# A change to a kernel

A Trainium2 kernel in Tile. Each change is traced through the code before it is run; then its result is given, and at the end why.

## The inputs

From the reference program:

~~~python
kernel_name = 'mk_sandwich_d1_jaxref_r4_d23767'
_drawn_inputs = setup_inputs
def setup_inputs(seed: int=0):
    np.random.seed(seed)
    _w = jnp.asarray
    def _L0_attn_setup():
        import jax, jax.numpy as jnp
        import numpy as np
        def log_g(x):
            return jnp.where(x >= 0, jnp.log(jax.nn.relu(x) + 0.5), -jax.nn.softplus(-x))
        key = jax.random.key(seed)
        k1, k2, k3 = jax.random.split(key, 3)
        B, S, D = (4, 1024, 512)
        D_INNER = int(D * 1.5)
        x = jax.random.normal(k1, (B, S, D), dtype=jnp.float32)
        w_hg = jax.random.normal(k2, (D, 2 * D_INNER), dtype=jnp.float32) * D ** (-0.5)
        w_out = jax.random.normal(k3, (D_INNER, D), dtype=jnp.float32) * D_INNER ** (-0.5)
        return {'x': x, 'w_hg': w_hg, 'w_out': w_out}
    _L0_attn_in = _L0_attn_setup()
    def _L0_ffn_setup():
        import jax, jax.numpy as jnp
        import numpy as np
        NUM_EXPERTS = 8
        TOP_K = 2
        EMB = 512
        MLP = 1024
        B, S = (4, 256)
        key = jax.random.key(seed)
        ks = jax.random.split(key, 5)
        scale_x = 1.0
        return {'x': jax.random.normal(ks[0], (B, S, EMB), dtype=jnp.float32), 'gate_kernel': jax.random.normal(ks[1], (EMB, NUM_EXPERTS), dtype=jnp.float32) / np.sqrt(EMB), 'w0_kernel': jax.random.normal(ks[2], (NUM_EXPERTS, EMB, MLP), dtype=jnp.float32) / np.sqrt(EMB), 'w1_kernel': jax.random.normal(ks[3], (NUM_EXPERTS, EMB, MLP), dtype=jnp.float32) / np.sqrt(EMB), 'wo_kernel': jax.random.normal(ks[4], (NUM_EXPERTS, MLP, EMB), dtype=jnp.float32) / np.sqrt(MLP)}
    _L0_ffn_in = _L0_ffn_setup()
    _d = {'L0_attn_x': _L0_attn_in['x'], 'L0_attn_w_hg': _L0_attn_in['w_hg'], 'L0_attn_w_out': _L0_attn_in['w_out'], 'L0_ffn_gate_kernel': _L0_ffn_in['gate_kernel'], 'L0_ffn_w0_kernel': _L0_ffn_in['w0_kernel'], 'L0_ffn_w1_kernel': _L0_ffn_in['w1_kernel'], 'L0_ffn_wo_kernel': _L0_ffn_in['wo_kernel']}
    _x0 = _d['L0_attn_x']
    _d['L0_attn_x'] = jax.random.normal(jax.random.fold_in(jax.random.key(seed), 1), (2, 1024, 512), dtype=_x0.dtype)
    del _x0
    return _d
def setup_inputs(seed=0):
    import zlib
    import numpy as np
    out = dict(_drawn_inputs(seed))
    spreads = {}
    factors = {}
    for name, (base, spread) in spreads.items():
        noise = np.random.default_rng([zlib.crc32(name.encode()), seed]).standard_normal(out[name].shape)
        drawn = base * np.exp(spread * noise) if base else spread * noise
        out[name] = jnp.asarray(drawn.astype(out[name].dtype))
    for name, factor in factors.items():
        out[name] = (out[name] * factor).astype(out[name].dtype)
    return out
~~~

## The kernel

This version passes the check below.

~~~python
import concourse.bass as bass
from concourse import mybir
from concourse._compat import with_exitstack
from concourse.bass import ts
F32 = mybir.dt.float32
I32 = mybir.dt.int32
U32 = mybir.dt.uint32
AF = mybir.ActivationFunctionType
ALU = mybir.AluOpType
AX = mybir.AxisListType
ET = mybir.EngineType
P = 128
EPS = 1e-5
class Op:
    __slots__ = (
        "eng", "call", "deps", "ns", "item", "lane", "count", "needed", "tick", "prio", "at", "done", "known",
        "waits", "left", "users", "batch", "load", "quiet", "columns", "follows",
    )
class Program:
    ENGINES = {"PE": "tensor", "ACT": "scalar", "DVE": "vector", "POOL": "gpsimd", "SP": "sync"}
    def __init__(self, nc):
        self.nc = nc
        self.ops = []
        self.places = {}
        self.log = {}
        self.lanes = {}
        self.item = None
    def sbuf(self, name, shape, at, dtype=F32):
        t = self.nc.alloc_sbuf_tensor_at(name, list(shape), dtype, offset=at).ap()
        size = 4
        for s in shape[1:]:
            size *= s
        self.places[t.tensor.name] = ("sbuf", at, size)
        return t
    def bank(self, name, i):
        t = self.nc.alloc_psum_tensor(name, [P, 512], F32).ap()
        self.places[t.tensor.name] = ("psum", i * 2048, 2048)
        return t
    def region(self, x):
        if not hasattr(x, "tensor"):
            return (x, 0, 1, 0, 1)
        space, at, size = self.places[x.tensor.name]
        per = size // 4
        dims = list(x.ap)
        p0, lo = divmod(x.offset, per)
        span = 1 + sum(step * (n - 1) for step, n in dims[1:])
        return (space, p0, p0 + dims[0][1], at + 4 * lo, at + 4 * (lo + span))
    def add(self, eng, call, reads, writes, ns, lane=None, batch=None, load=0, quiet=False, columns=0, after=(), follows=()):
        o = Op()
        o.eng, o.call, o.ns, o.lane, o.batch, o.load = eng, call, ns, lane, batch, load
        o.item = self.item if eng == "PE" else None
        o.columns = columns
        o.quiet = quiet
        o.prio, o.needed, o.tick, o.count = len(self.ops), False, None, None
        o.deps = {d.prio: d for d in after}
        o.follows = follows
        for x, is_write in [(x, False) for x in reads] + [(x, True) for x in writes]:
            r = self.region(x)
            kept = []
            for a in self.log.setdefault(r[0], []):
                ra, wa, oa = a
                if (is_write or wa) and ra[1] < r[2] and r[1] < ra[2] and ra[3] < r[4] and r[3] < ra[4]:
                    if oa is not o:
                        o.deps[oa.prio] = oa
                    if is_write and r[1] <= ra[1] and ra[2] <= r[2] and r[3] <= ra[3] and ra[4] <= r[4]:
                        continue
                if eng == "PE" and oa.eng == "PE" and r == ra and is_write == wa:
                    continue
                kept.append(a)
            kept.append((r, is_write, o))
            self.log[r[0]] = kept
        if lane is not None:
            state = self.lanes.setdefault(lane, [None, 0, None, []])
            if batch is None or state[2] != batch:
                for d in state[3]:
                    o.deps[d.prio] = d
                state[2], state[3] = batch, []
            state[1] += 1
            state[3].append(o)
            o.batch = state[3]
        self.ops.append(o)
        return o
    def __getattr__(self, eng):
        if eng not in self.ENGINES:
            raise AttributeError(eng)
        return Recorder(self, eng)
    def schedule(self):
        ops = self.ops
        for o in ops:
            for d in list(o.deps.values()):
                if d.lane is not None and d.batch is not o.batch:
                    o.deps.update((x.prio, x) for x in d.batch)
            assert all(p < o.prio for p in o.deps)
        for o in ops:
            o.left, o.users, o.at = len(o.deps) + len(o.follows), [], None
        for o in ops:
            for d in [*o.deps.values(), *o.follows]:
                d.users.append(o)
        ready = {e: [] for e in self.ENGINES}
        free = {e: 0.0 for e in self.ENGINES}
        inside = {e: None for e in self.ENGINES}
        queue = {e: [o for o in ops if o.eng == e] for e in self.ENGINES}
        head = {e: 0 for e in self.ENGINES}
        order = {e: [] for e in self.ENGINES}
        dma_free, total = 0.0, 0
        def release(o):
            o.at = max([d.done for d in o.deps.values()], default=0.0)
            ready[o.eng].append(o)
        for o in ops:
            if not o.left:
                release(o)
        while total < len(ops):
            best = None
            for e, rs in ready.items():
                if e == "PE":
                    if head[e] == len(queue[e]):
                        continue
                    c = queue[e][head[e]]
                    if c.at is None:
                        continue
                    c = (max(free[e], c.at), c.prio, c)
                else:
                    c = min(((max(free[e], r.at), r.prio, r) for r in rs), default=None, key=lambda c: c[:2])
                    if c is None:
                        continue
                if best is None or c[:2] < best[:2]:
                    best = c
            start, _, o = best
            e = o.eng
            ready[e].remove(o)
            head[e] += 1
            free[e] = start + o.ns
            if o.lane is None:
                o.done = start + o.ns + 60
            else:
                dma_free = max(dma_free, start) + o.load
                o.done = dma_free + 2000
            order[e].append(o)
            total += 1
            for u in o.users:
                u.left -= 1
                if not u.left:
                    release(u)
        return order
    def place(self, order):
        streams = self.ops
        position = {}
        for e, os_ in order.items():
            for i, o in enumerate(os_):
                position[o.prio] = i
        heads, sequence = {e: 0 for e in order}, []
        seen = set()
        while len(sequence) < len(streams):
            moved = False
            for e, os_ in order.items():
                while heads[e] < len(os_) and all(d in seen for d in os_[heads[e]].deps):
                    o = os_[heads[e]]
                    seen.add(o.prio)
                    sequence.append(o)
                    heads[e] += 1
                    moved = True
            assert moved, "the streams wait for each other"
        lane_counts = {}
        for o in streams:
            if o.lane is not None:
                lane_counts[o.lane] = lane_counts.get(o.lane, 0) + 16
                o.count = lane_counts[o.lane]
        last = {e: {} for e in order}
        for o in sequence:
            known = dict(last[o.eng])
            o.waits = {}
            for d in sorted(o.deps.values(), key=lambda d: -d.prio):
                if d.lane is not None:
                    key, value, tell = ("dma", d.lane), max(x.count for x in d.batch), d.batch
                elif d.eng == o.eng and (d.eng == "PE" or d.quiet):
                    continue
                else:
                    key, value, tell = ("eng", d.eng), position[d.prio], [d]
                if known.get(key, -1) >= value:
                    continue
                o.waits[key] = value
                if d.lane is None:
                    d.needed = True
                for x in tell:
                    for k, v in x.known.items():
                        known[k] = max(known.get(k, -1), v)
                known[key] = value
            last[o.eng] = known
            o.known = dict(known)
            if o.lane is None:
                o.known[("eng", o.eng)] = max(o.known.get(("eng", o.eng), -1), position[o.prio])
        for os_ in order.values():
            count = 0
            for o in os_:
                if o.lane is None:
                    count += o.needed
                    o.count = count
    def emit(self):
        nc = self.nc
        order = self.schedule()
        self.place(order)
        sems = {e: nc.alloc_semaphore(f"s_{e}") for e in order}
        for i, lane in enumerate(self.lanes):
            self.lanes[lane][0] = nc.alloc_semaphore(f"d_{i}")
        def waits(o):
            for (kind, name), value in o.waits.items():
                if kind == "dma":
                    yield self.lanes[name][0], value
                else:
                    yield sems[name], order[name][value].count
        def one(eng, o, *args):
            for s, v in waits(o):
                eng.wait_ge(s, v)
            i = o.call(eng, *args[: o.columns])
            if o.lane is not None:
                i.then_inc(self.lanes[o.lane][0], 16)
            elif o.needed:
                i.then_inc(sems[o.eng], 1)
        for e, os_ in order.items():
            eng = getattr(nc, self.ENGINES[e])
            i = 0
            while i < len(os_):
                item = os_[i].item
                if item is None:
                    one(eng, os_[i])
                    i += 1
                    continue
                k = i
                while k < len(os_) and os_[k].item is item:
                    k += 1
                for arm in eng.Switch(item.values["PE"], len(item.sizes), hint=item.label):
                    for o in os_[i:k]:
                        one(eng, o, item.sizes[arm])
                i = k
        for lane, (s, n, _, _) in self.lanes.items():
            nc.sync.wait_ge(s, 16 * n)
class Recorder:
    def __init__(self, program, eng):
        self.program, self.eng = program, eng
    def __getattr__(self, name):
        program, eng = self.program, self.eng
        def record(*args, ns=None, **kw):
            aps = [a for a in (*args, *kw.values()) if hasattr(a, "tensor")]
            out, ins = aps[0], aps[1:]
            if name == "matmul" and not kw["start"]:
                ins = [*ins, out]
            size = 1
            for s in (aps[1] if name == "bn_stats" else out).shape[1:]:
                size *= s
            if ns is None:
                ns = {"PE": 20 + 1.68 * size, "ACT": 180 + 0.83 * size, "DVE": 120 + 1.1 * size}.get(eng, 200 + 2 * size)
                if name == "tensor_tensor_scan":
                    ns = 180 + 2.1 * size
            return program.add(eng, lambda e: getattr(e, name)(*args, **kw), ins, [out], ns)
        return record
class Item:
    def __init__(self, slot, sizes):
        self.slot, self.sizes, self.values, self.label = slot, sizes, {}, f"item{slot}"
def mingru_then_moe(nc, x, w_hg, w_out, w_gate, w0, w1, wo, out):
    B, S, D = x.shape
    DI = w_out.shape[0]
    E = w_gate.shape[1]
    M = w0.shape[2]
    T = B * S
    CH = 512
    NB = T // CH
    BPS = S // CH
    NT = CH // P
    TT = T // P
    KD = D // P
    KE = DI // P
    KM = M // P
    W = 512
    REG = T + W
    STEP = 32
    NS = W // STEP
    LEAST_A = 2 * (T - CH) // E
    LEAST_Z = 2 * CH // E
    NR = (2 * T - LEAST_A - LEAST_Z + E * (W - 1)) // W
    NI = NR + 2
    MORE = NR - (2 * T - 2 * W) // W
    NQ = 4
    A = W // 32
    g = Program(nc)
    xf = x.rearrange("b s d -> (b s) d")
    of = out.rearrange("b s d -> (b s) d")
    xs = nc.dram_tensor("xs_scratch", (E * REG, D), F32, kind="Internal").ap()
    ys = nc.dram_tensor("ys_scratch", (NI * W, D), F32, kind="Internal").ap()
    at = [16512]
    def keep(name, shape, dtype=F32):
        size = 4
        for s in shape[1:]:
            size *= s
        t = g.sbuf(name, shape, at[0], dtype)
        at[0] += (size + 31) // 32 * 32
        return t
    ident = keep("ident", [P, P])
    ones = keep("ones", [P, P])
    before = keep("before", [P, P])
    x_sb = [keep(f"x{i}", [P, D]) for i in range(TT)]
    wg_sb = keep("wg", [P, KD, E])
    hot = keep("hot", [P, 2, TT, E])
    tw = keep("tw", [P, 2, TT])
    row = keep("row", [P, 2, TT])
    row_i = keep("row_i", [P, 2, TT], I32)
    where_i = keep("where_i", [P, 2, TT], I32)
    taken = keep("taken", [P, E])
    minus_half = keep("minus_half", [P, 1])
    by = keep("by", [P, 4, E])
    first_e, total, z_one, count, start_e, so_far = (
        keep(n, [P, E]) for n in ("first_e", "total", "z_one", "count", "start_e", "so_far")
    )
    z_no = keep("z_no", [P, 1])
    first_n = keep("first_n", [P, 1])
    last_n = keep("last_n", [P, 1])
    table_i = keep("table_i", [P, 3, NR], I32)
    table_a = keep("table_a", [P, 3], I32)
    table_z = keep("table_z", [P, 3], I32)
    nums = {}
    for name, shape, pattern, base in (
        ("expert", [P, NT, E], [[0, NT], [1, E]], 0),
        ("first_row", [P, E], [[REG, E]], 0),
        ("fill", [P, E, NT], [[0, E], [W, NT]], 0),
        ("item_no", [P, NR, E], [[1, NR], [0, E]], 0),
        ("steps", [P, E, NS], [[0, E], [STEP, NS]], 0),
        ("item_steps", [P, NR, NS], [[0, NR], [STEP, NS]], 0),
        ("up_to", [P, NR], [[1, NR]], 1),
    ):
        nums[name] = (keep(name, shape), g.sbuf(name + "_i", shape, 163840 + 2048 * len(nums), I32), pattern, base)
    RING = 5952
    ring_at, ring_pos, ring_n = at[0], [0], [0]
    at[0] += RING
    def little(shape, dtype=F32):
        size = 4
        for s in shape[1:]:
            size *= s
        size = (size + 31) // 32 * 32
        if ring_pos[0] + size > RING:
            ring_pos[0] = 0
        t = g.sbuf(f"little{ring_n[0]}", shape, ring_at + ring_pos[0], dtype)
        ring_pos[0] += size
        ring_n[0] += 1
        return t
    K = 1024
    base = (at[0] + 63) // 64 * 64
    weights = []
    for i in range(2):
        b = base + i * 48 * K
        weights.append(
            (
                g.sbuf(f"w0_{i}", [P, KD, M], b),
                g.sbuf(f"w1_{i}", [P, KD, M], b + 16 * K),
                g.sbuf(f"wo_{i}", [P, KM, D], b + 32 * K),
            )
        )
    u = base + 48 * K
    v = base + 96 * K
    whg_sb = g.sbuf("whg", [P, KE, 2, KD, P], u)
    wout_sb = g.sbuf("wout", [P, KE, D], u + 24 * K)
    zcs = [[g.sbuf(f"{n}{i}", [P, CH], u + 36 * K + 2048 * (2 * k + i)) for i in range(2)] for k, n in enumerate("zcs")]
    h_sb = [g.sbuf(f"h{i}", [P, KE, CH], v + i * 12 * K) for i in range(2)]
    xT = [g.sbuf(f"xT{i}", [P, KD, CH], v + 24 * K + i * 8 * K) for i in range(2)]
    y_sb = [g.sbuf(f"y{i}", [P, D], v + 40 * K + 2 * K * i) for i in range(6)]
    yT = [g.sbuf(f"yT{i}", [P, KD, P], v + 52 * K + i * 2 * K) for i in range(4)]
    xn_in = [g.sbuf(f"xn_in{i}", [P, D], v + 60 * K + i * 2 * K) for i in range(2)]
    xn_gru = [g.sbuf(f"xn_gru{i}", [P, D], v + 64 * K + i * 2 * K) for i in range(2)]
    nought = g.sbuf("nought", [P, W // P, D], v + 24 * K + 8 * K)
    xT_item = [g.sbuf(f"xTi{i}", [P, KD, A, 32], v + (0, 56)[i] * K) for i in range(2)]
    inter = [g.sbuf(f"inter{m}", [P, W], v + 8 * K + 2 * K * m) for m in range(KM)]
    z_item = [g.sbuf(f"zi{i}", [P, A, P], v + 24 * K + i * 8 * K) for i in range(2)]
    yo_item = [g.sbuf(f"yo{i}", [P, A, NQ, 32], v + 40 * K + i * 8 * K) for i in range(2)]
    si_item = [g.sbuf(f"si{i}", [P, W], v + 64 * K + i * 2 * K) for i in range(2)]
    NG = 8
    got = [[g.sbuf(f"got{c}_{i}", [P, D], base + (2 * i + c) * 2 * K) for i in range(NG)] for c in range(2)]
    assert v + 68 * K <= 229376, v + 68 * K
    banks = [g.bank(f"bank{i}", i) for i in range(8)]
    pa, pb, po, tp = banks[0:2], banks[2:4], banks[4:6], banks[6:8]
    turns = {}
    def turn(name, of_them):
        turns[name] = turns.get(name, -1) + 1
        return of_them[turns[name] % len(of_them)]
    def dma(eng, dst, src, lane, nbytes, reads=None, writes=None, batch=None, after=(), follows=()):
        made = [f if callable(f) else (lambda f=f: f) for f in (dst, src)]
        return g.add(
            eng,
            lambda e: e.dma_start(made[0](), made[1]()),
            [src] if reads is None else reads,
            [dst] if writes is None else writes,
            {"POOL": 1000}.get(eng, 60),
            lane=lane,
            batch=batch,
            load=nbytes / 320,
            after=after,
            follows=follows,
        )
    g.POOL.memset(minus_half, -0.5)
    g.POOL.memset(ones, 1.0)
    g.POOL.affine_select(
        ident, ones, pattern=[[-1, P]], compare_op=ALU.is_equal, fill=0.0, base=0, channel_multiplier=1
    )
    w_hg_v = w_hg.rearrange("(k p) (f c e) -> p c f k e", p=P, f=2, e=P)
    def load_x(n, after=()):
        for i in range(n * NT, (n + 1) * NT):
            dma("SP", x_sb[i], xf[ts(i, P), :], f"x{i}", P * D * 4, reads=[], after=after)
    load_x(0)
    for c in range(KE):
        for f in (1, 0):
            eng = "SP" if c else "ACT"
            dma(eng, whg_sb[:, c, f], w_hg_v[:, c, f], f"whg{c}_{f}", P * KD * P * 4, reads=[])
    g.ACT.activation(little([P, 1]), minus_half, AF.Sigmoid)
    load_x(1)
    dma("SP", wout_sb, w_out.rearrange("(k p) d -> p k d", p=P), "wout", P * KE * D * 4, reads=[])
    dma("SP", wg_sb, w_gate.rearrange("(k p) e -> p k e", p=P), "wg", P * KD * E * 4, reads=[])
    load_x(2)
    load_x(3)
    g.POOL.affine_select(
        before, ones, pattern=[[1, P]], compare_op=ALU.is_gt, fill=0.0, base=0, channel_multiplier=-1
    )
    for name, (f, i, pattern, from_) in nums.items():
        g.POOL.iota(i, pattern=pattern, base=from_, channel_multiplier=0)
        g.DVE.tensor_copy(f, i)
    expert, first_row, fill, item_no, steps, item_steps, up_to = (nums[n][0] for n in nums)
    g.POOL.memset(taken, 0.0)
    g.POOL.memset(nought, 0.0)
    def clear_rows(after):
        for e in range(E):
            dma(
                "SP", xs[e * REG : e * REG + W, :].rearrange("(a p) d -> p a d", p=P), nought, "nought", W * D * 4,
                writes=[("xs", "nought", e)], batch="nought", after=after,
            )
        dma(
            "SP", ys[ts(NI - 1, W), :].rearrange("(a p) d -> p a d", p=P), nought, "nought", W * D * 4,
            writes=[("ys", NI - 1, b) for b in range(NQ)], batch="nought", after=after,
        )
    def mean_and_rstd(src):
        st, mv, rstd = little([P, 6]), little([P, 2]), little([P, 1])
        g.DVE.bn_stats(st, src)
        g.DVE.bn_aggr(mv, st)
        g.DVE.tensor_scalar(rstd, mv[:, 1:2], EPS, None, ALU.add)
        g.POOL.tensor_tensor(rstd, rstd, minus_half, ALU.pow, ns=600)
        return mv[:, 0:1], rstd
    def turned(src, dst):
        pt = turn("tp", tp)
        for k in range(KD):
            g.PE.transpose(pt[:, ts(k, P)], src[:, ts(k, P)], ident)
        g.ACT.copy(dst, pt.rearrange("p (k t) -> p k t", k=KD))
    def norm_x(n):
        for t in range(NT):
            i = n * NT + t
            mean, rstd = mean_and_rstd(x_sb[i])
            xn = turn("xn_in", xn_in)
            g.DVE.tensor_scalar(xn, x_sb[i], mean, rstd, ALU.subtract, ALU.mult)
            turned(xn, xT[n % 2][:, :, ts(t, P)])
    def scan(n, chunks):
        for _ in scan_parts(n, chunks):
            pass
    def scan_parts(n, chunks):
        for ec in chunks:
            pp = {}
            for f, which in ((1, pb), (0, pa)):
                pp[f] = turn(f"g{f}", which)
                for k in range(KD):
                    last_mm[0] = g.PE.matmul(
                        pp[f], whg_sb[:, ec, f, k], xT[n % 2][:, k, :], start=(k == 0), stop=(k == KD - 1)
                    )
                if f:
                    yield
            z, c, s = (turn(f"zcs{k}", zcs[k]) for k in range(3))
            g.ACT.activation(z, pp[1], AF.Sigmoid)
            g.ACT.activation(c, pp[1], AF.Sigmoid, scale=-1.0)
            g.ACT.activation(s, pp[0], AF.Sigmoid)
            g.DVE.scalar_tensor_tensor(s, pp[0], 0.5, s, ALU.add, ALU.max)
            g.DVE.tensor_mul(z, z, s)
            g.DVE.tensor_tensor_scan(
                h_sb[n % 2][:, ec, :],
                c,
                z,
                0.0 if n % BPS == 0 else h_sb[(n - 1) % 2][:, ec, CH - 1 : CH],
                ALU.mult,
                ALU.add,
            )
    last_mm = [None]
    y_of = {}
    def project(n):
        for t in range(NT):
            i = n * NT + t
            pp = turn("po", po)
            for ec in range(KE):
                g.PE.matmul(pp, h_sb[n % 2][:, ec, ts(t, P)], wout_sb[:, ec, :], start=(ec == 0), stop=(ec == KE - 1))
            mean, rstd = mean_and_rstd(pp)
            xn = turn("xn_gru", xn_gru)
            g.DVE.tensor_scalar(xn, pp, mean, rstd, ALU.subtract, ALU.mult)
            g.DVE.tensor_add(x_sb[i], x_sb[i], xn)
            mean, rstd = mean_and_rstd(x_sb[i])
            y = y_of[i] = turn("y", y_sb)
            g.DVE.tensor_scalar(y, x_sb[i], mean, rstd, ALU.subtract, ALU.mult)
    routed = {}
    def turn_y(n):
        routed[n] = [turn("yT", yT) for t in range(NT)]
        for t in range(NT):
            turned(y_of[n * NT + t], routed[n][t])
    def route(n):
        mine = slice(n * NT, (n + 1) * NT)
        mx, ix, lg = little([P, NT, 8]), little([P, NT, 8], U32), little([P, NT, E])
        pl = turn("tp", tp)[:, 0 : NT * E].rearrange("p (t e) -> p t e", t=NT)
        for t in range(NT):
            for k in range(KD):
                g.PE.matmul(pl[:, t, :], routed[n][t][:, k, :], wg_sb[:, k, :], start=(k == 0), stop=(k == KD - 1), ns=230)
        g.DVE.tensor_copy(lg, pl)
        for t in range(NT):
            g.DVE.max(mx[:, t, :], lg[:, t, :])
            g.DVE.max_index(ix[:, t, :], mx[:, t, :], lg[:, t, :])
        fx = little([P, NT, 2])
        g.DVE.tensor_copy(fx, ix[:, :, 0:2])
        for c in range(2):
            g.DVE.tensor_tensor(
                hot[:, c, mine, :], expert, fx[:, :, c : c + 1].to_broadcast([P, NT, E]), ALU.is_equal
            )
        both = little([P, NT, E])
        g.DVE.tensor_add(both, hot[:, 0, mine, :], hot[:, 1, mine, :])
        prior = little([P, NT, E])
        g.DVE.tensor_copy(prior[:, 0, :], taken)
        for t in range(1, NT):
            g.DVE.tensor_add(prior[:, t, :], prior[:, t - 1, :], both[:, t - 1, :])
        g.DVE.tensor_add(taken, prior[:, NT - 1, :], both[:, NT - 1, :])
        df = little([P, NT])
        g.DVE.tensor_sub(df, mx[:, :, 0], mx[:, :, 1])
        g.ACT.activation(tw[:, 0, mine], df, AF.Sigmoid)
        g.ACT.activation(tw[:, 1, mine], df, AF.Sigmoid, scale=-1.0)
        routed[n] = both, prior
    def rank(n):
        mine = slice(n * NT, (n + 1) * NT)
        both, prior = (a.rearrange("p t e -> p (t e)") for a in routed[n])
        pr = turn("tp", tp)[:, 0 : NT * E]
        g.PE.matmul(pr, before, both, start=True, stop=False, ns=280)
        g.PE.matmul(pr, ones, prior, start=False, stop=True, ns=280)
        ranks = little([P, NT, E])
        g.DVE.tensor_add(
            ranks, pr.rearrange("p (t e) -> p t e", t=NT), first_row.unsqueeze(1).to_broadcast([P, NT, E])
        )
        for c in range(2):
            pick = little([P, NT, E])
            g.DVE.tensor_mul(pick, ranks, hot[:, c, mine, :])
            g.DVE.tensor_reduce(row[:, c, mine], pick, AX.X, ALU.add)
        g.DVE.tensor_scalar(row_i[:, :, mine], row[:, :, mine], float(W), None, ALU.add)
        for i in range(n * NT, (n + 1) * NT):
            for c in range(2):
                g.add(
                    "POOL",
                    lambda e, c=c, i=i: e.indirect_dma_start(
                        xs, bass.IndirectOffsetOnAxis(ap=row_i[:, c, i : i + 1], axis=0), y_of[i], None
                    ),
                    [row_i[:, c, i : i + 1], y_of[i]], [("xs", c, i)], 1270, lane=f"xs{i}", batch=i,
                    load=P * D * 4 / 320,
                )
    def counts():
        pc = turn("tp", tp)[:, 0:E]
        g.PE.matmul(pc, ones, taken, start=True, stop=True, ns=280)
        return pc
    def most(of_expert, ns=None):
        mx, ix, f, one = little([P, 8]), little([P, 8], U32), little([P, 1]), little([P, E])
        g.DVE.max(mx, of_expert)
        g.DVE.max_index(ix, mx, of_expert)
        g.DVE.tensor_copy(f, ix[:, 0:1])
        g.DVE.tensor_scalar(one, expert[:, 0, :], f, None, ALU.is_equal)
        return mx[:, 0:1], f, one
    def in_steps(n):
        over, size = little([P, NS]), little([P, 1])
        g.DVE.tensor_scalar(over, steps[:, 0, :], n, None, ALU.is_lt)
        g.DVE.tensor_reduce(size, over, AX.X, ALU.add)
        return size
    def first_table():
        pc = counts()
        g.DVE.tensor_copy(so_far, pc)
        mx, f, one = most(so_far)
        g.DVE.tensor_scalar(first_n, mx, float(W), None, ALU.min)
        g.DVE.scalar_tensor_tensor(table_a[:, 1:2], f, float(REG), first_n, ALU.mult, ALU.add)
        g.DVE.tensor_copy(table_a[:, 0:1], f)
        g.DVE.tensor_scalar(table_a[:, 2:3], in_steps(first_n), -float(LEAST_A // STEP), None, ALU.add)
        g.DVE.tensor_scalar(first_e, one, first_n, None, ALU.mult)
    def other_tables():
        pc = counts()
        g.DVE.tensor_copy(total, pc)
        new = little([P, E])
        g.DVE.tensor_sub(new, total, so_far)
        mx, f, one = most(new)
        g.DVE.tensor_copy(last_n, mx)
        g.DVE.tensor_copy(z_no, f)
        g.DVE.tensor_copy(z_one, one)
        left, width = by[:, 1, :], by[:, 2, :]
        g.DVE.tensor_sub(left, total, first_e)
        z = little([P, E])
        g.DVE.tensor_scalar(z, one, last_n, None, ALU.mult)
        g.DVE.tensor_sub(left, left, z)
        over = little([P, E, NT])
        g.DVE.tensor_tensor(over, left.unsqueeze(2).to_broadcast([P, E, NT]), fill, ALU.is_gt)
        g.DVE.tensor_reduce(count, over, AX.X, ALU.add)
        used, spare = little([P, 1]), little([P, MORE])
        g.DVE.tensor_reduce(used, count, AX.X, ALU.add)
        g.DVE.tensor_scalar(used, used, -1.0, float(NR), ALU.mult, ALU.add)
        g.DVE.tensor_scalar(spare, up_to[:, 0:MORE], used, None, ALU.is_le)
        for i in range(MORE):
            length, parts = little([P, E]), little([P, E])
            g.DVE.tensor_scalar(parts, count, 1.0, None, ALU.max)
            g.DVE.reciprocal(parts, parts)
            g.DVE.tensor_mul(length, left, parts)
            _, _, one = most(length)
            g.DVE.scalar_tensor_tensor(count, one, spare[:, i : i + 1], count, ALU.mult, ALU.add)
        fit = little([P, E, NS])
        g.DVE.tensor_mul(fit, steps, count.unsqueeze(2).to_broadcast([P, E, NS]))
        g.DVE.tensor_tensor(fit, left.unsqueeze(2).to_broadcast([P, E, NS]), fit, ALU.is_gt)
        g.DVE.tensor_reduce(width, fit, AX.X, ALU.add)
        g.DVE.tensor_scalar(width, width, float(STEP), None, ALU.mult)
        end, start = little([P, E]), start_e
        g.DVE.tensor_tensor_scan(end, ones[:, 0:E], count, 0.0, ALU.mult, ALU.add)
        g.DVE.tensor_sub(start, end, count)
        three, step = little([P, 3, E]), little([P, 3, E])
        at_start = little([P, E])
        g.DVE.tensor_mul(at_start, width, start)
        g.DVE.tensor_add(three[:, 0, :], left, at_start)
        g.DVE.tensor_add(by[:, 0, :], first_row, first_e)
        g.DVE.tensor_sub(three[:, 1, :], by[:, 0, :], at_start)
        g.DVE.tensor_copy(three[:, 2, :], width)
        g.DVE.tensor_copy(step, three)
        g.DVE.tensor_sub(step[:, :, 0 : E - 1], three[:, :, 0 : E - 1], three[:, :, 1:E])
        later = little([P, NR, E])
        g.DVE.tensor_tensor(later, end.unsqueeze(1).to_broadcast([P, NR, E]), item_no, ALU.is_gt)
        sums = little([P, 3, NR])
        for i in range(3):
            part = little([P, NR, E])
            g.DVE.tensor_mul(part, later, step[:, i : i + 1, :].to_broadcast([P, NR, E]))
            g.DVE.tensor_reduce(sums[:, i, :], part, AX.X, ALU.add)
        past, ends, size = little([P, NR]), little([P, NR]), little([P, NR])
        g.DVE.tensor_reduce(past, later, AX.X, ALU.add)
        g.DVE.tensor_scalar(past, past, -1.0, float(E), ALU.mult, ALU.add)
        g.DVE.tensor_scalar(table_i[:, 0, :], past, float(E - 1), None, ALU.min)
        before_it = little([P, NR])
        g.DVE.tensor_mul(before_it, sums[:, 2, :], item_no[:, :, 0])
        g.DVE.tensor_sub(size, sums[:, 0, :], before_it)
        g.DVE.tensor_tensor(size, size, sums[:, 2, :], ALU.min)
        g.DVE.tensor_add(ends, sums[:, 1, :], before_it)
        g.DVE.tensor_add(table_i[:, 1, :], ends, size)
        many, n_steps = little([P, NR, NS]), little([P, NR])
        g.DVE.tensor_tensor(many, size.unsqueeze(2).to_broadcast([P, NR, NS]), item_steps, ALU.is_gt)
        g.DVE.tensor_reduce(n_steps, many, AX.X, ALU.add)
        g.DVE.tensor_scalar(table_i[:, 2, :], n_steps, -1.0, 0.0, ALU.add, ALU.max)
        z_row, z_at = little([P, E]), little([P, 1])
        g.DVE.tensor_add(z_row, total, first_row)
        g.DVE.tensor_mul(z_row, z_row, z_one)
        g.DVE.tensor_reduce(z_at, z_row, AX.X, ALU.add)
        g.DVE.tensor_copy(table_z[:, 1:2], z_at)
        g.DVE.tensor_copy(table_z[:, 0:1], z_no)
        g.DVE.tensor_scalar(table_z[:, 2:3], in_steps(last_n), -float(LEAST_Z // STEP), None, ALU.add)
        g.DVE.tensor_scalar(by[:, 3, :], start, 2.0, float(W), ALU.add, ALU.mult)
    def places(c):
        n = TT
        of_pair = [little([P, n]) for _ in range(4)]
        for i in range(4):
            pick = little([P, n, E])
            g.DVE.tensor_mul(
                pick, hot[:, c], by[:, i : i + 1, :].to_broadcast([P, n, E])
            )
            g.DVE.tensor_reduce(of_pair[i], pick, AX.X, ALU.add)
        start, length, width, slot = of_pair
        r = little([P, n])
        g.DVE.tensor_sub(r, row[:, c, :], start)
        cuts, no = little([P, n, NR]), little([P, n])
        g.DVE.tensor_mul(
            cuts, width.unsqueeze(2).to_broadcast([P, n, NR]), up_to.unsqueeze(1).to_broadcast([P, n, NR])
        )
        g.DVE.tensor_tensor(cuts, r.unsqueeze(2).to_broadcast([P, n, NR]), cuts, ALU.is_ge)
        g.DVE.tensor_reduce(no, cuts, AX.X, ALU.add)
        ends, at_ = little([P, n]), little([P, n])
        g.DVE.scalar_tensor_tensor(ends, no, 1.0, width, ALU.add, ALU.mult)
        g.DVE.tensor_tensor(ends, ends, length, ALU.min)
        g.DVE.scalar_tensor_tensor(at_, no, float(W), slot, ALU.mult, ALU.add)
        g.DVE.tensor_add(at_, at_, r)
        g.DVE.tensor_sub(at_, at_, ends)
        other, is_it = little([P, n]), little([P, n])
        g.DVE.scalar_tensor_tensor(other, r, float(W), at_, ALU.add, ALU.subtract)
        g.DVE.tensor_scalar(is_it, r, 0.0, None, ALU.is_lt)
        g.DVE.tensor_mul(other, other, is_it)
        z, is_z = little([P, n]), little([P, n])
        g.DVE.tensor_sub(z, r, length)
        g.DVE.tensor_scalar(is_z, z, 0.0, None, ALU.is_ge)
        g.DVE.tensor_scalar(z, z, last_n, float(NI * W), ALU.subtract, ALU.add)
        g.DVE.tensor_sub(z, z, at_)
        g.DVE.tensor_mul(z, z, is_z)
        g.DVE.tensor_add(at_, at_, other)
        g.DVE.tensor_add(where_i[:, c, :], at_, z)
    def register(item, engine, eng_type, key, cell, hi):
        return g.add(
            engine,
            lambda e: item.values.__setitem__(
                key, nc.values_load(cell, engines=[eng_type], min_val=0, max_val=hi)
            ),
            [cell], [], 300, quiet=True,
        )
    sizes = [STEP * (i + 1) for i in range(NS)]
    first = Item(0, sizes[LEAST_A // STEP - 1 :])
    last = Item(NI - 1, sizes[LEAST_Z // STEP - 1 :])
    items = [first] + [Item(j, sizes) for j in range(1, NI - 1)] + [last]
    def cells(it, k):
        if it is first or it is last:
            return (table_a if it is first else table_z)[0:1, k : k + 1]
        return table_i[0:1, k, it.slot - 1 : it.slot]
    def fetch(it):
        j = it.slot
        at_row = register(it, "SP", ET.SP, "row", cells(it, 1), E * REG - W)
        of_e = register(it, "SP", ET.SP, "expert", cells(it, 0), E - 1)
        z = z_item[j % 2]
        blocks = range(NB - 1 if it is first else NB)
        a, b, c = weights[j % 2]
        def up_half(half, follows=()):
            for name, t, src in (("a", a, w0), ("b", b, w1)):
                dma(
                    "SP", t[:, :, ts(half, M // 2)],
                    lambda src=src: src[bass.ds(it.values["expert"], 1), :, ts(half, M // 2)].rearrange(
                        "o (p k) m -> p (o k) m", k=KD
                    ),
                    f"{name}{j % 2}{half}", D * M * 2, reads=[], after=[of_e], follows=follows,
                )
        def tokens():
            return [
                dma(
                    "SP", z[ts(b, 32)],
                    lambda b=b: xs[bass.ds(it.values["row"], W), ts(b, P)].rearrange("(a i) f -> i a f", i=32),
                    f"z{j % 2}", W * P * 4,
                    reads=[("xs", "nought", e) for e in range(E)]
                    + [("xs", c, n * NT + t) for c in range(2) for n in blocks for t in range(NT)],
                    batch=f"z{j}", after=[at_row],
                )
                for b in range(NQ)
            ]
        up_half(0)
        z_loads = tokens()
        up_half(1, follows=z_loads)
        for half in range(2):
            dma(
                "SP", c[:, ts(half, KM // 2), :],
                lambda half=half: wo[bass.ds(it.values["expert"], 1), ts(half, M // 2), :].rearrange(
                    "o (k p) d -> p (o k) d", p=P
                ),
                f"c{j % 2}{half}", D * M * 2, reads=[], after=[of_e], follows=z_loads,
            )
    def turn_in(it):
        j = it.slot
        g.DVE.transpose(xT_item[j % 2], z_item[j % 2].rearrange("p a (j k) -> p k a j", k=KD), ns=3900)
    def branch(its):
        group = table_i[0:1, 2, its[0].slot - 1 : its[-1].slot] if len(its) > 1 else cells(its[0], 2)
        def load(e):
            _, values = nc.values_load_multi_w_load_instructions(
                group, engines=[ET.PE], min_val=0, max_val=len(its[0].sizes) - 1,
                skip_runtime_bounds_check_because="it is a count of steps that are at most that many",
            )
            for it, value in zip(its, values):
                it.values["PE"] = value
        g.add("PE", load, [group], [], 300, quiet=True)
    def run(it, between=None):
        j = it.slot
        a, b, c = weights[j % 2]
        g.item = it
        xt = xT_item[j % 2].rearrange("p k a i -> p k (a i)")
        down = [po[0], po[1], tp[0], tp[1]]
        def mm(dst, w, rhs, first, last):
            g.add(
                "PE",
                lambda e, n: e.matmul(dst[:, W - n : W], w, rhs[:, W - n : W], start=first, stop=last),
                [w, rhs] if first else [w, rhs, dst], [dst], 862, columns=1,
            )
        def down_part(m, q):
            mm(down[q], c[:, m, ts(q, P)], inter[m], m == 0, m == KM - 1)
        LAG = 4
        for m in range(KM):
            p0, p1 = turn("g0", pa), turn("g1", pb)
            for dst, w in ((p0, a), (p1, b)):
                for k in range(KD):
                    mm(dst, w[:, k, ts(m, P)], xt[:, k, :], k == 0, k == KD - 1)
            si = turn("si", si_item)
            g.ACT.activation(si, p0, AF.Silu)
            g.DVE.tensor_mul(inter[m], si, p1)
            if between and m in between:
                between[m]()
            if m >= LAG:
                for q in range(NQ):
                    down_part(m - LAG, q)
            if m == KM - 2 and it is not first and it is not last:
                after = items[j + 1]
                g.add(
                    "PE", lambda e: e.switch_hint(after.values["PE"], len(after.sizes), label=after.label),
                    [], [], 100, quiet=True,
                )
        yo = yo_item[j % 2]
        for q in range(NQ):
            for m in range(KM - LAG, KM):
                down_part(m, q)
            g.DVE.transpose(yo[:, :, q, :], down[q].rearrange("p (a i) -> p a i", i=32))
        for b in range(NQ):
            dma(
                "ACT" if it is last and b % 2 else "SP", ys[ts(j, W), ts(b, P)].rearrange("(a i) f -> i a f", i=32),
                yo[ts(b, 32)].rearrange("p a c j -> p a (c j)"),
                f"yo{j % 2}_{b}", W * P * 4, writes=[("ys", j, b)],
            )
        g.item = None
    def finish(n):
        slots = range(NI if n == NB - 1 else NI - 1)
        source = ys[0 : len(slots) * W, :]
        for i in range(n * NT, (n + 1) * NT):
            y0, y1 = got[0][i % NG], got[1][i % NG]
            for c, dst in ((0, y0), (1, y1)):
                g.add(
                    "POOL",
                    lambda e, c=c, i=i, dst=dst: e.indirect_dma_start(
                        dst, None, source, bass.IndirectOffsetOnAxis(ap=where_i[:, c, i : i + 1], axis=0)
                    ),
                    [where_i[:, c, i : i + 1]] + [("ys", j, b) for j in slots for b in range(NQ)], [dst], 1270,
                    lane=f"got{i % NG}", batch=i, load=P * D * 4 / 320,
                )
            g.ACT.activation(y0, y0, AF.Copy, scale=tw[:, 0, i : i + 1])
            g.DVE.scalar_tensor_tensor(y0, y1, tw[:, 1, i : i + 1], y0, ALU.mult, ALU.add)
            mean, rstd = mean_and_rstd(y0)
            g.DVE.tensor_scalar(y0, y0, mean, rstd, ALU.subtract, ALU.mult)
            g.DVE.tensor_add(
                y1.rearrange("p (c b j) -> p b c j", c=NQ, b=NQ), y0.rearrange("p (b c j) -> p b c j", c=NQ, b=NQ),
                x_sb[i].rearrange("p (c b j) -> p b c j", c=NQ, b=NQ),
            )
            dma("SP", of[ts(i, P), :], y1, f"out{i % NG}", P * D * 4, writes=[("out", i)])
    norm_x(0)
    scan(0, range(0, 2))
    clear_rows([last_mm[0]])
    scan(0, range(2, 4))
    norm_x(1)
    scan(0, range(4, KE))
    scan(1, range(0, 4))
    norm_x(2)
    scan(1, range(4, KE))
    project(0)
    scan(2, range(0, 1))
    turn_y(0)
    scan(2, range(1, 2))
    route(0)
    scan(2, range(2, 3))
    rank(0)
    scan(2, range(3, 4))
    norm_x(3)
    scan(2, range(4, KE))
    project(1)
    scan(3, range(0, 1))
    turn_y(1)
    scan(3, range(1, 2))
    route(1)
    scan(3, range(2, 3))
    rank(1)
    project(2)
    scan(3, range(3, 4))
    turn_y(2)
    scan(3, range(4, 5))
    route(2)
    half = scan_parts(3, range(5, KE))
    next(half)
    rank(2)
    first_table()
    fetch(first)
    turn_in(first)
    next(half, None)
    project(3)
    branch([first])
    def last_tables():
        rank(3)
        other_tables()
    run(first, {0: lambda: turn_y(3), 1: lambda: route(3), 2: last_tables})
    branch(items[1:-1])
    branch([last])
    for it in items[1:3]:
        fetch(it)
    turn_in(items[1])
    for c in range(2):
        places(c)
    for j in range(1, NI):
        if j + 1 < NI:
            turn_in(items[j + 1])
        run(items[j])
        if j + 2 < NI:
            fetch(items[j + 2])
    for n in range(NB):
        finish(n)
    g.emit()
@with_exitstack
def kernel_body(ctx, tc, *args):
    with tc.tile_critical():
        mingru_then_moe(tc.nc, *args)
_INS = [
    "L0_attn_x",
    "L0_attn_w_hg",
    "L0_attn_w_out",
    "L0_ffn_gate_kernel",
    "L0_ffn_w0_kernel",
    "L0_ffn_w1_kernel",
    "L0_ffn_wo_kernel",
]
_OUTS = [((2, 1024, 512), "float32")]
def kernel(**inputs):
    import numpy as _np
    import concourse.bacc as _bacc
    import concourse.tile as _tile
    from concourse import mybir as _mybir
    from concourse.bass_utils import run_bass_kernel_spmd as _run
    nc = _bacc.Bacc("TRN2", target_bir_lowering=False, num_devices=1)
    arrays, args = {}, []
    for name in _INS:
        a = _np.ascontiguousarray(inputs[name])
        arrays[f"in_{name}_dram"] = a
        args.append(nc.dram_tensor(f"in_{name}_dram", a.shape, _mybir.dt.from_np(a.dtype), kind="ExternalInput").ap())
    for i, (shape, dtype) in enumerate(_OUTS):
        dt = _mybir.dt.from_np(_np.dtype(dtype))
        args.append(nc.dram_tensor(f"out_{i}_dram", shape, dt, kind="ExternalOutput").ap())
    with _tile.TileContext(nc) as tc:
        kernel_body(tc, *args)
    r = _run(nc, [arrays], core_ids=[0])
    got = tuple(r.results[0][f"out_{i}_dram"] for i in range(len(_OUTS)))
    return got[0]
~~~

## The check

Each version is built for the chip and then run in the instruction-level simulator with its race detector on. The run must end, and the outputs must be finite and agree with the reference within bounds. A version can fail by a data race, a semaphore race, a deadlock, NaN or inf, wrong values, a read of memory that it has not written, or a refusal by the build. The simulator fills memory that was never written with NaN and refuses most reads of bytes that still belong to an earlier tile. Tile gives a tile its slot at its first write; tiles of one tag take their slots in the order in which the code first writes them, while other ready work may be reordered; a deadlock over slots is found when the kernel is built. The race detector takes semaphore waits and drains, with what follows from them, as order. Queue order serves between TensorE's matmuls and transposes, except in the row-tile case below; on another engine it does not order a compute instruction's write after an earlier compute instruction's read, whatever the distance. It also counts as data races, when nothing orders them, two engines on one PSUM bank and 32-partition quadrant, reads included; two matmuls from different row tiles of one tiling mode into one bank and quadrant; and two Pool instructions in which different Q7 cores both read or both write the same 16 partitions, the cores being counted from each operand's start partition. A wait on an engine's compute instruction covers its earlier compute instructions. Most reads of SBUF or PSUM bytes last written under another tensor's name are refused, padding included.

## Change 1, to the kernel above

~~~diff
--- before.py
+++ after.py
@@ -2,6 +2,7 @@
 from concourse import mybir
 from concourse._compat import with_exitstack
 from concourse.bass import ts
+from concourse.expressions import RuntimeValue
 F32 = mybir.dt.float32
 I32 = mybir.dt.int32
 U32 = mybir.dt.uint32
@@ -14,7 +15,7 @@
 class Op:
     __slots__ = (
         "eng", "call", "deps", "ns", "item", "lane", "count", "needed", "tick", "prio", "at", "done", "known",
-        "waits", "left", "users", "batch", "load", "quiet", "columns", "follows",
+        "waits", "left", "users", "batch", "load", "quiet", "columns", "follows", "urgent",
     )
 class Program:
     ENGINES = {"PE": "tensor", "ACT": "scalar", "DVE": "vector", "POOL": "gpsimd", "SP": "sync"}
@@ -45,13 +46,14 @@
         p0, lo = divmod(x.offset, per)
         span = 1 + sum(step * (n - 1) for step, n in dims[1:])
         return (space, p0, p0 + dims[0][1], at + 4 * lo, at + 4 * (lo + span))
-    def add(self, eng, call, reads, writes, ns, lane=None, batch=None, load=0, quiet=False, columns=0, after=(), follows=()):
+    def add(self, eng, call, reads, writes, ns, lane=None, batch=None, load=0, quiet=False, columns=0, after=(), follows=(), urgent=False):
         o = Op()
         o.eng, o.call, o.ns, o.lane, o.batch, o.load = eng, call, ns, lane, batch, load
         o.item = self.item if eng == "PE" else None
         o.columns = columns
         o.quiet = quiet
         o.prio, o.needed, o.tick, o.count = len(self.ops), False, None, None
+        o.urgent = urgent
         o.deps = {d.prio: d for d in after}
         o.follows = follows
         for x, is_write in [(x, False) for x in reads] + [(x, True) for x in writes]:
@@ -120,7 +122,10 @@
                         continue
                     c = (max(free[e], c.at), c.prio, c)
                 else:
-                    c = min(((max(free[e], r.at), r.prio, r) for r in rs), default=None, key=lambda c: c[:2])
+                    c = min(
+                        ((max(free[e], r.at), r.prio - len(ops) * r.urgent, r) for r in rs), default=None,
+                        key=lambda c: c[:2],
+                    )
                     if c is None:
                         continue
                 if best is None or c[:2] < best[:2]:
@@ -239,7 +244,7 @@
         self.program, self.eng = program, eng
     def __getattr__(self, name):
         program, eng = self.program, self.eng
-        def record(*args, ns=None, **kw):
+        def record(*args, ns=None, urgent=False, **kw):
             aps = [a for a in (*args, *kw.values()) if hasattr(a, "tensor")]
             out, ins = aps[0], aps[1:]
             if name == "matmul" and not kw["start"]:
@@ -251,7 +256,7 @@
                 ns = {"PE": 20 + 1.68 * size, "ACT": 180 + 0.83 * size, "DVE": 120 + 1.1 * size}.get(eng, 200 + 2 * size)
                 if name == "tensor_tensor_scan":
                     ns = 180 + 2.1 * size
-            return program.add(eng, lambda e: getattr(e, name)(*args, **kw), ins, [out], ns)
+            return program.add(eng, lambda e: getattr(e, name)(*args, **kw), ins, [out], ns, urgent=urgent)
         return record
 class Item:
     def __init__(self, slot, sizes):
@@ -357,14 +362,16 @@
     v = base + 96 * K
     whg_sb = g.sbuf("whg", [P, KE, 2, KD, P], u)
     wout_sb = g.sbuf("wout", [P, KE, D], u + 24 * K)
-    zcs = [[g.sbuf(f"{n}{i}", [P, CH], u + 36 * K + 2048 * (2 * k + i)) for i in range(2)] for k, n in enumerate("zcs")]
+    zcs = [
+        [g.sbuf(f"{n}{i}", [P, CH], base + 36 * K + 2048 * (2 * k + i)) for i in range(2)] for k, n in enumerate("zcs")
+    ]
     h_sb = [g.sbuf(f"h{i}", [P, KE, CH], v + i * 12 * K) for i in range(2)]
     xT = [g.sbuf(f"xT{i}", [P, KD, CH], v + 24 * K + i * 8 * K) for i in range(2)]
-    y_sb = [g.sbuf(f"y{i}", [P, D], v + 40 * K + 2 * K * i) for i in range(6)]
+    y_sb = [g.sbuf(f"y{i}", [P, D], (v + 40 * K if i < 6 else u + 24 * K) + 2 * K * i) for i in range(8)]
     yT = [g.sbuf(f"yT{i}", [P, KD, P], v + 52 * K + i * 2 * K) for i in range(4)]
     xn_in = [g.sbuf(f"xn_in{i}", [P, D], v + 60 * K + i * 2 * K) for i in range(2)]
     xn_gru = [g.sbuf(f"xn_gru{i}", [P, D], v + 64 * K + i * 2 * K) for i in range(2)]
-    nought = g.sbuf("nought", [P, W // P, D], v + 24 * K + 8 * K)
+    nought = g.sbuf("nought", [P, W // P, D], v + 40 * K)
     xT_item = [g.sbuf(f"xTi{i}", [P, KD, A, 32], v + (0, 56)[i] * K) for i in range(2)]
     inter = [g.sbuf(f"inter{m}", [P, W], v + 8 * K + 2 * K * m) for m in range(KM)]
     z_item = [g.sbuf(f"zi{i}", [P, A, P], v + 24 * K + i * 8 * K) for i in range(2)]
@@ -379,7 +386,7 @@
     def turn(name, of_them):
         turns[name] = turns.get(name, -1) + 1
         return of_them[turns[name] % len(of_them)]
-    def dma(eng, dst, src, lane, nbytes, reads=None, writes=None, batch=None, after=(), follows=()):
+    def dma(eng, dst, src, lane, nbytes, reads=None, writes=None, batch=None, after=(), follows=(), load=None):
         made = [f if callable(f) else (lambda f=f: f) for f in (dst, src)]
         return g.add(
             eng,
@@ -389,20 +396,23 @@
             {"POOL": 1000}.get(eng, 60),
             lane=lane,
             batch=batch,
-            load=nbytes / 320,
+            load=load or nbytes / 320,
             after=after,
             follows=follows,
         )
     g.POOL.memset(minus_half, -0.5)
     g.POOL.memset(ones, 1.0)
     g.POOL.affine_select(
-        ident, ones, pattern=[[-1, P]], compare_op=ALU.is_equal, fill=0.0, base=0, channel_multiplier=1
+        ident, ones, pattern=[[-1, P]], compare_op=ALU.is_equal, fill=0.0, base=0, channel_multiplier=1, ns=300
     )
     w_hg_v = w_hg.rearrange("(k p) (f c e) -> p c f k e", p=P, f=2, e=P)
-    def load_x(n, after=()):
+    def load_x(n, engines=("SP",)):
         for i in range(n * NT, (n + 1) * NT):
-            dma("SP", x_sb[i], xf[ts(i, P), :], f"x{i}", P * D * 4, reads=[], after=after)
-    load_x(0)
+            dma(
+                engines[i % len(engines)], x_sb[i], xf[ts(i, P), :], f"x{i}", P * D * 4, reads=[],
+                load=None if n else (2400, 800)[i > 0],
+            )
+    load_x(0, ("SP", "ACT"))
     for c in range(KE):
         for f in (1, 0):
             eng = "SP" if c else "ACT"
@@ -414,14 +424,13 @@
     load_x(2)
     load_x(3)
     g.POOL.affine_select(
-        before, ones, pattern=[[1, P]], compare_op=ALU.is_gt, fill=0.0, base=0, channel_multiplier=-1
+        before, ones, pattern=[[1, P]], compare_op=ALU.is_gt, fill=0.0, base=0, channel_multiplier=-1, ns=300
     )
     for name, (f, i, pattern, from_) in nums.items():
-        g.POOL.iota(i, pattern=pattern, base=from_, channel_multiplier=0)
+        g.POOL.iota(i, pattern=pattern, base=from_, channel_multiplier=0, ns=300)
         g.DVE.tensor_copy(f, i)
     expert, first_row, fill, item_no, steps, item_steps, up_to = (nums[n][0] for n in nums)
     g.POOL.memset(taken, 0.0)
-    g.POOL.memset(nought, 0.0)
     def clear_rows(after):
         for e in range(E):
             dma(
@@ -437,7 +446,7 @@
         g.DVE.bn_stats(st, src)
         g.DVE.bn_aggr(mv, st)
         g.DVE.tensor_scalar(rstd, mv[:, 1:2], EPS, None, ALU.add)
-        g.POOL.tensor_tensor(rstd, rstd, minus_half, ALU.pow, ns=600)
+        g.POOL.tensor_tensor(rstd, rstd, minus_half, ALU.pow, ns=600, urgent=True)
         return mv[:, 0:1], rstd
     def turned(src, dst):
         pt = turn("tp", tp)
@@ -449,12 +458,9 @@
             i = n * NT + t
             mean, rstd = mean_and_rstd(x_sb[i])
             xn = turn("xn_in", xn_in)
-            g.DVE.tensor_scalar(xn, x_sb[i], mean, rstd, ALU.subtract, ALU.mult)
+            g.DVE.tensor_scalar(xn, x_sb[i], mean, rstd, ALU.subtract, ALU.mult, urgent=True)
             turned(xn, xT[n % 2][:, :, ts(t, P)])
     def scan(n, chunks):
-        for _ in scan_parts(n, chunks):
-            pass
-    def scan_parts(n, chunks):
         for ec in chunks:
             pp = {}
             for f, which in ((1, pb), (0, pa)):
@@ -463,8 +469,6 @@
                     last_mm[0] = g.PE.matmul(
                         pp[f], whg_sb[:, ec, f, k], xT[n % 2][:, k, :], start=(k == 0), stop=(k == KD - 1)
                     )
-                if f:
-                    yield
             z, c, s = (turn(f"zcs{k}", zcs[k]) for k in range(3))
             g.ACT.activation(z, pp[1], AF.Sigmoid)
             g.ACT.activation(c, pp[1], AF.Sigmoid, scale=-1.0)
@@ -826,6 +830,7 @@
             )
             dma("SP", of[ts(i, P), :], y1, f"out{i % NG}", P * D * 4, writes=[("out", i)])
     norm_x(0)
+    g.POOL.memset(nought, 0.0, ns=1900)
     scan(0, range(0, 2))
     clear_rows([last_mm[0]])
     scan(0, range(2, 4))
@@ -845,24 +850,20 @@
     norm_x(3)
     scan(2, range(4, KE))
     project(1)
+    project(2)
+    turn_y(1)
     scan(3, range(0, 1))
-    turn_y(1)
+    route(1)
+    turn_y(2)
     scan(3, range(1, 2))
-    route(1)
+    rank(1)
+    route(2)
     scan(3, range(2, 3))
-    rank(1)
-    project(2)
-    scan(3, range(3, 4))
-    turn_y(2)
-    scan(3, range(4, 5))
-    route(2)
-    half = scan_parts(3, range(5, KE))
-    next(half)
     rank(2)
     first_table()
     fetch(first)
+    scan(3, range(3, KE))
     turn_in(first)
-    next(half, None)
     project(3)
     branch([first])
     def last_tables():
~~~

### Trace

**Step 1. The hunks in order.**
- A new import, `RuntimeValue`, is used by no printed line.
- `Op` gains `urgent`. `add`, `record` and the candidate key in `schedule` carry it.
- `zcs` moves from `u + 36 * K` to `base + 36 * K` (six 2 KiB buffers).
- `y_sb` grows from 6 to 8, with the new two at `u + 24 * K + 2 * K * i`.
- `nought` moves from `v + 32 * K` to `v + 40 * K`. Its memset is recorded after `norm_x(0)`.
- `dma` gets a `load` estimate. `load_x(0)` alternates SP and ACT.
- Several Pool cost estimates change, and the `pow` and the `xn` of `norm_x` become urgent.
- `scan_parts` folds back into `scan`, without the yields.
- The order of blocks 1 to 3 changes: `project(2)` comes earlier, and `scan(3, range(3, KE))` is recorded after `fetch(first)`.

**Step 2. The urgent key.** Can it issue an operation before its dependencies? Candidates come from `ready`, which `release` fills only once `u.left` is 0. The key merely ranks ready work of one engine at equal start. `place` then computes positions and waits from that final order. No wait disappears, and every real order still respects `deps`.

**Step 3. x loads on ACT.** With `engines[i % 2]`, tiles 0 and 2 go to SP and tiles 1 and 3 to ACT. Each has its own lane `x{i}`, so each has its own semaphore reaching 16. The Trainium skill's DMA page has ACT as a legal HWDGE issuer, and says only the full 16 means that the data landed. The waits use 16 per DMA, so this is sound. `load` is only an estimate.

**Step 4. nought at v+40K.** Its shape is [128, 4, 512] fp32, which is 8 KiB, so it spans v+40K to v+48K, the bytes of `y0` to `y3`. The memset is recorded before `clear_rows` and is its first writer. `project(0)` writes `y0` later and finds the DMA reads in the log, so it waits for the whole "nought" batch. The read is under nought's own name.

**Step 5. y_sb[6] and y_sb[7].** They sit at u+36K and u+38K. `wout` ends at u+24K+12K = u+36K, so it is not touched. `weights[1]` has `wo_1` at u+32K to u+48K, loaded by `fetch(items[1])` after `run(first)`. The last users of these slots are y14 and y15, read by `turn_y(3)` and the scatters of `rank(3)`, both recorded before that fetch. The log adds those waits.

**Step 6. Reuse of y and yT in the new order.** `project(1)` fills slots 4 to 7, and `project(2)` fills 0 to 3 after `rank(0)` has read them. `turn_y(1)` takes all four yT, `route(1)` reads them, and only then does `turn_y(2)` rewrite them. `project(3)` writes slots 4 to 7 after `rank(1)`. In each case the consumer is recorded before the next writer.

**Step 7. h and xT.** `scan(3, ...)` writes `h_sb[1]` after `project(1)` read it, and reads the last columns of `h_sb[0]`. `turn_in(first)` writes `xT_item[0]` at v+0 over `h_sb[0]`. It is recorded after `scan(3, range(3, KE))`, so the carries are taken first. `z_item[0]` covers v+24K to v+32K, which is `xT[0]`, last read by scan 2. Scan 3 reads `xT[1]` at v+32K, so `fetch(first)` does not hit it.

**Step 8. zcs against weights[0].** With `base`, the six buffers are z0 36K, z1 38K, c0 40K, c1 42K, s0 44K and s1 46K, ending at 48K. `weights[0]` has w0_0 at 0 to 16K, w1_0 at 16K to 32K and wo_0 at 32K to 48K. Row m of `wo_0` is 512×4 = 2 KiB, at 32K + 2K·m. So z0 is row 2, z1 row 3, c0 row 4, c1 row 5, s0 row 6 and s1 row 7. The question is whether every use of zcs is finished before `wo_0` is loaded.

**Step 9. First and middle scans.** Scans 0 to 2 and `scan(3, range(0, 3))` are recorded before `fetch(first)`. That makes 18 + 3 = 21 turns. The two DMAs into `c[:, ts(half, KM // 2), :]` find those reads and writes in the log and wait for them. Up to here there is no clash.

**Step 10. The last scans.** The new text is `fetch(first)` and then `scan(3, range(3, KE))`, that is ec = 3, 4, 5. Those are turns 21, 22 and 23, so the buffer indices are 1, 0, 1. Each runs `g.ACT.activation(z, pp[1], AF.Sigmoid)` and its companions, writing z, c and s. All six buffers are therefore rewritten after the `wo_0` load in recorded order. `first.slot` is 0, so `weights[j % 2]` is indeed `weights[0]`.

**Step 11. Could the scheduler save it by running the scans before the load?** In `add`, the activation's region overlaps the write of a `wo_0` half, and `ra[3] < r[4] and r[3] < ra[4]` holds. Therefore `o.deps[oa.prio] = oa`. The 2 KiB write does not cover the 8 KiB half, but the dependency is recorded. ACT waits for the lane's count, and the Sigmoid lands after the weights on every schedule. The old zcs lay in `weights[1]`, which is fetched only after `run(first)`, so the old tail scan was harmless there.

**Step 12. Deadlock or race from this?** The `wo_0` load waits on earlier zcs users, and its `follows=z_loads` orders only scheduling. The z loads need scatters of blocks 0 to 2, all recorded earlier. The late scans wait for the load. Every edge points to a smaller `prio`, so there is no cycle. The overwrite is ordered, so it is not a race either.

**Step 13. The read.** `run(first)` calls `down_part(m, q)`, whose matmul takes `c[:, m, ts(q, P)]` as its weights. Nothing reloads `wo_0` between. Rows 0 and 1 are still wo. Row 2, first read at loop m = 6 (LAG 4), was last written as zcs z0, with rows 3 to 7 likewise zcs. The matmul thus reads, under the name `wo_0`, bytes last written under another tensor's name, which the check refuses. Without that refusal, six of the eight contraction blocks for item 0 would be finite garbage, giving wrong outputs.

**Step 14. Remaining places.** The import depends on a module whose contents are not printed. The ring of `little` keeps `both` and `prior` of `route(n)` until `rank(n)` with few allocations between, well below 5952 bytes. The top of SBUF is unchanged, since v is unchanged and nothing passes v+68K.

**Step 15. Weighing.** The finding of steps 10 to 13 is certain on every schedule, because the tracker itself enforces the harmful order. It would be met first as a refused read of `wo_0` bytes that belong to zcs. Wrong values are the second choice should the read be let through. The forecast is a failure by a read of another tensor's data.

Verdict before the run: it reads memory that it has not written, or goes out of bounds (chance of passing: 3 in 100).

### Result

The version read memory that it had not written, or went out of bounds.

~~~text
RuntimeError: Attempt to read data for sbuf tensor wo_0_113 (id: 62) accessed memory that's potentially conflicting with
  - z0_119 (line 30, id: 68)
~~~

## Trying a fix

Steps 10 to 13 find it: wo_0_113 (id 62) is the weight tile, z0_119 (id 68) the zcs buffer over its row 2, rewritten at turn 22. Recording `scan(3, range(3, KE))` before `fetch(first)` makes the load the last writer and leaves every buffer where the change put it.

~~~diff
--- before.py
+++ after.py
@@ -862,6 +862,6 @@
     rank(2)
     first_table()
+    scan(3, range(3, KE))
     fetch(first)
-    scan(3, range(3, KE))
     turn_in(first)
     project(3)
~~~

All 24 zcs turns now precede the `wo_0` writes, so the tracker makes both halves wait for them, and no later zcs write exists. No address moves and `fetch` records nothing on PE, so the matmul order stays. `turn_in(first)` still follows the last carry from `h_sb[0]`. No cycle arises, since every edge points backwards. The remaining risk is a second fault among the 8 `y_sb` slots or the moved `nought`; steps 4 to 6 hold there. Chance of passing: 91 in 100.

The patched version passed the check.

The run confirms that recording the tail of the scan before `fetch(first)` removes the refused read; the patched version was not run on a chip. The patch cures the fault: both halves of the `wo_0` load now wait for the last uses of `zcs`. In change 1 the uses of `zcs` in the last three blocks of scan 3 waited for that load instead. The unused import passed along untested alone. No other place needs mending.

## Why change 1 failed

The deciding rule is the check's: most reads of SBUF or PSUM bytes last written under another tensor's name are refused, and the matmul's read of its weights is one of them. Before the change `zcs` lay in `weights[1]`, whose load is recorded only after `run(first)`, and so after the tail of the scan.

A chip would be harmed too: the code orders the overwrite, so six of the eight blocks of `wo_0` would be wrong for the first item (not run).

The trace in hindsight. Steps 8 to 11 decided it and hold: the offsets, the turns that fall after the load, and the tracked dependency that forces the harmful order. Step 13 holds as well and named the reading matmul and the row.

The pass of the patched version bears out, for the simulator, what steps 3 to 7 concluded about the ACT loads, `nought`, `y_sb` and the new block order, though no run tested these hunks alone. Step 14 left the import open, since its module is not printed; the patched version keeps it and passed. The trace named no second fault, and the run showed none.

To carry over. When a scratch buffer moves into the bytes of a later load, check that every use of the scratch is recorded before that load or after the last read of the loaded data; an automatic dependency tracker orders the two but does not protect the loaded data.
